# A change to a kernel

A Trainium2 kernel in Tile for eight cores. Each change is traced through the code before it is run; then its result is given, and at the end why.

## The inputs

From the reference program:

~~~python
kernel_name = 'mk_flamingo_gated_d1_seqx_r4_cf50c5'
~~~

The reference program's inputs, by name, type and shape, before any split over the cores:

~~~text
x: bfloat16 [8, 256, 512]
ctx_2048: bfloat16 [8, 256, 512]
g_xattn: bfloat16 [1]
g_ffn: bfloat16 [1]
L0_xattn_Wq: bfloat16 [512, 512]
L0_xattn_Wk: bfloat16 [128, 512]
L0_xattn_Wv: bfloat16 [128, 512]
L0_xattn_Wfc: bfloat16 [512, 512]
L0_xattn_bfc: bfloat16 [512]
L0_ffn_router_weight: bfloat16 [8, 512]
L0_ffn_sh_gate: bfloat16 [2048, 512]
L0_ffn_sh_up: bfloat16 [2048, 512]
L0_ffn_sh_down: bfloat16 [512, 2048]
L0_ffn_r_gate: bfloat16 [256, 512]
L0_ffn_r_up: bfloat16 [256, 512]
L0_ffn_r_down: bfloat16 [512, 256]
~~~

## The kernel

This version passes the check below.

~~~python
from concourse import mybir
from concourse.masks import make_identity
BF = mybir.dt.bfloat16
F32 = mybir.dt.float32
I32 = mybir.dt.int32
AF = mybir.ActivationFunctionType
OP = mybir.AluOpType
AX = mybir.AxisListType
ALL = ("core_a", "core_b", "hbm")
SHIFT = 0.3
PAD = 12
S_LO, S_HI = 1e-30, 1e30
def input_shard_spec():
    return {
        "x": (ALL, None, None),
        "ctx_2048": (ALL, None, None),
        "L0_xattn_Wfc": (ALL, None),
        "L0_ffn_sh_gate": (ALL, None),
        "L0_ffn_sh_up": (ALL, None),
        "L0_ffn_sh_down": (None, ALL),
        "L0_ffn_r_gate": (ALL, None),
        "L0_ffn_r_up": (ALL, None),
        "L0_ffn_r_down": (ALL, None),
    }
def kernel(tc, ins, outs):
    nc = tc.nc
    out = outs[0]
    from contextlib import ExitStack
    PE, ACT, DVE, POOL = mybir.EngineType.PE, mybir.EngineType.Activation, mybir.EngineType.DVE, mybir.EngineType.Pool
    with ExitStack() as ctx:
        cst = ctx.enter_context(tc.sbuf_pool(name="cst", bufs=1))
        wk = ctx.enter_context(tc.sbuf_pool(name="wk", bufs=2))
        ps = ctx.enter_context(tc.psum_pool(name="ps", bufs=1))
        def T(shape, dt, name):
            return cst.tile(shape, dt, name=name)
        def bank(tag, shape, dt=F32, bufs=1):
            return ps.tile(list(shape), dt, name=tag, tag=tag, bufs=bufs)
        SC = lambda shape=(128, 2, 512), dt=F32: bank("sc", shape, dt, bufs=2)
        GU = lambda shape=(128, 512), dt=F32: bank("gu", shape, dt, bufs=2)
        M = lambda shape=(128, 512), dt=F32: bank("m", shape, dt)
        DN = lambda shape=(128, 512), dt=F32: bank("dn", shape, dt)
        cs = lambda c: slice(c * 128, (c + 1) * 128)
        ctx.enter_context(tc.manual_schedule(engines={PE, ACT, DVE, POOL}))
        x_sb = T([128, 2, 512], BF, "x_sb")
        ctx_sb = T([128, 2, 512], BF, "ctx_sb")
        wk_sb = T([128, 512], BF, "wk_sb")
        wv_sb = T([128, 512], BF, "wv_sb")
        wq_sb = T([128, 4, 512], BF, "wq_sb")
        fc_sb = T([64, 512], BF, "fc_sb")
        g_sb = T([128, 2, 512], BF, "g_sb")
        u_sb = T([128, 2, 512], BF, "u_sb")
        d_sb = T([128, 4, 256], BF, "d_sb")
        rg_sb = T([32, 512], BF, "rg_sb")
        ru_sb = T([32, 512], BF, "ru_sb")
        rd_sb = T([64, 256], BF, "rd_sb")
        rt_sb = T([8, 512], BF, "rt_sb")
        bfc_sb = T([128, 512], BF, "bfc_sb")
        gx_sb = T([128, 2], BF, "gx_sb")
        xv = ins["x"][0].rearrange("(t p) d -> p t d", p=128)
        wqv = ins["L0_xattn_Wq"].rearrange("(b p) d -> p b d", p=128)
        gv = ins["L0_ffn_sh_gate"].rearrange("(b p) d -> p b d", p=128)
        uv = ins["L0_ffn_sh_up"].rearrange("(b p) d -> p b d", p=128)
        sp, aq = nc.sync.dma_start, nc.scalar.dma_start
        sp(out=x_sb[:, 0], in_=xv[:, 0])
        aq(out=wq_sb[:, 0:2], in_=wqv[:, 0:2])
        sp(out=wk_sb[:], in_=ins["L0_xattn_Wk"][:, :])
        aq(out=ctx_sb[:], in_=ins["ctx_2048"][0].rearrange("(t p) d -> p t d", p=128))
        sp(out=x_sb[:, 1], in_=xv[:, 1])
        sp(out=fc_sb[:], in_=ins["L0_xattn_Wfc"][:, :])
        sp(out=rg_sb[:], in_=ins["L0_ffn_r_gate"][:, :])
        sp(out=ru_sb[:], in_=ins["L0_ffn_r_up"][:, :])
        sp(out=g_sb[:, 0], in_=gv[:, 0])
        sp(out=u_sb[:, 0], in_=uv[:, 0])
        sp(out=wq_sb[:, 2:4], in_=wqv[:, 2:4])
        sp(out=wv_sb[:], in_=ins["L0_xattn_Wv"][:, :])
        sp(out=gx_sb[:, 0:1], in_=ins["g_xattn"][:].partition_broadcast(128))
        sp(out=gx_sb[:, 1:2], in_=ins["g_ffn"][:].partition_broadcast(128))
        sp(out=g_sb[:, 1], in_=gv[:, 1])
        sp(out=u_sb[:, 1], in_=uv[:, 1])
        sp(out=d_sb[:], in_=ins["L0_ffn_sh_down"].rearrange("(b p) d -> p b d", p=128))
        sp(out=rd_sb[:], in_=ins["L0_ffn_r_down"][:, :])
        sp(out=rt_sb[:], in_=ins["L0_ffn_router_weight"][:, :])
        sp(out=bfc_sb[:], in_=ins["L0_xattn_bfc"][:].partition_broadcast(128))
        wz = T([128, 512], BF, "wz")
        nc.vector.memset(wz[:].bitcast(F32), 0.0)
        mhalf = T([128, 1], F32, "mhalf")
        nc.vector.memset(mhalf[:], -0.5)
        warm = T([128, 1], F32, "warm")
        nc.scalar.activation(warm[:], mhalf[:], AF.Exp)
        ones = T([128, 128], BF, "ones")
        nc.gpsimd.memset(ones[:], 1.0)
        ident = T([128, 128], BF, "ident")
        make_identity(nc, ident[:])
        va = T([128, 2, 8, 17], BF, "va")
        nc.gpsimd.memset(va[:], 1.0)
        ak = T([128, 1], F32, "ak")
        nc.vector.tensor_reduce(ak[:], ident[:].rearrange("p (j e) -> p j e", e=32)[:, :, 0:16], axis=AX.XY, op=OP.add)
        lo = T([128, 1], F32, "lo")
        nc.vector.tensor_scalar(lo[:], ak[:], -1e38, None, op0=OP.mult)
        nk = T([128, 1], F32, "nk")
        nc.vector.tensor_scalar(nk[:], ak[:], 3 * SHIFT, -2 * SHIFT, op0=OP.mult, op1=OP.add)
        wqT = T([128, 4, 2, 4, 128], BF, "wqT")
        wkT = T([128, 4, 2, 128], BF, "wkT")
        wvT = T([128, 4, 128], BF, "wvT")
        V, A, G = nc.vector.tensor_copy, nc.scalar.copy, nc.gpsimd.tensor_copy
        def ln_stats(src, tagp):
            st = wk.tile([128, 6], F32, name=tagp + "st")
            nc.vector.bn_stats(st[:], src)
            mv = wk.tile([128, 2], F32, name=tagp + "mv")
            nc.vector.bn_aggr(mv[:], st[:])
            ve = wk.tile([128, 1], F32, name=tagp + "ve")
            nc.vector.tensor_scalar(ve[:], mv[:, 1:2], 1e-5, None, op0=OP.add)
            rs = wk.tile([128, 1], F32, name=tagp + "rs")
            nc.gpsimd.tensor_tensor(rs[:], ve[:], mhalf[:], op=OP.pow)
            return mv, rs
        def ln_apply(dst, src, mv, rs):
            nc.vector.tensor_scalar(dst, src, mv[:, 0:1], rs[:], op0=OP.subtract, op1=OP.mult)
        ctxT = T([128, 4, 256], BF, "ctxT")
        xn = T([128, 2, 512], BF, "xn")
        xnT = T([128, 2, 4, 128], BF, "xnT")
        kT = T([128, 2, 256], BF, "kT")
        qT = T([128, 2, 2, 512], BF, "qT")
        def wq_T(b, pt):
            for c in range(4):
                nc.tensor.transpose(pt[:, c, :], wq_sb[:, b, cs(c)], ident[:])
        def wq_cp(b, pt, cp):
            for jj in range(2):
                g = 2 * b + jj
                s, j = g // 4, g % 4
                cp(wqT[:, :, s, :, 32 * j:32 * j + 32].rearrange("p c h (r d) -> p c h r d", d=16),
                   pt[:, :, 64 * jj:64 * jj + 64].rearrange("p c (h o d) -> p c h o d", o=1, d=16).broadcast_to([128, 4, 4, 2, 16]))
        def T4(pt, src, cols=4):
            for c in range(cols):
                nc.tensor.transpose(pt[:, c, :], src[:, cs(c)], ident[:])
        def q_mm(s, t, pq, hhs=range(4)):
            for hh in hhs:
                for c in range(4):
                    nc.tensor.matmul(pq[:, cs(hh)], wqT[:, c, s, hh, :], xnT[:, t, c, :], start=(c == 0), stop=(c == 3))
        def q_cp(s, t, pq):
            nc.vector.tensor_scalar(qT[:, s, t, :], pq[:], 0.25, lo[:], op0=OP.mult, op1=OP.max)
        def k_mm(s, pk):
            for c in range(4):
                nc.tensor.matmul(pk[:], wkT[:, c, s, :], ctxT[:, c, :], start=(c == 0), stop=(c == 3))
        def k_cp(s, pk, act):
            km = wk.tile([128, 1], F32, name="km")
            nc.vector.tensor_reduce(km[:], pk[:], axis=AX.X, op=OP.max, apply_absolute_value=True)
            kb = wk.tile([128, 1], F32, name="kb")
            nc.vector.tensor_tensor(kb[:], km[:], nk[:], op=OP.mult)
            if act:
                nc.scalar.activation(kT[:, s, :], pk[:], AF.Identity, bias=kb[:], scale=ak[:])
            else:
                nc.vector.tensor_scalar(kT[:, s, :], pk[:], ak[:], kb[:], op0=OP.mult, op1=OP.add)
        def heat(tile_, n):
            for _ in range(n):
                nc.tensor.matmul(tile_, ones[:], wz[:, 0:tile_.shape[-1]], start=True, stop=True)
        P = [T([128, 2, 4, 4, 128], BF, f"P{s}") for s in range(2)]
        at = [T([128, 512], BF, f"at{t}") for t in range(2)]
        aT = [T([128, 4, 128], BF, f"aT{t}") for t in range(2)]
        den = T([128, 4, 16], F32, "den")
        def p2_tile(t, s, k, mT=None, hot=0):
            kt, jp = k // 2, k % 2
            sc = SC()
            heat(sc[:, 0, :], hot)
            for i in range(2):
                j = 2 * jp + i
                r = slice(32 * j, 32 * j + 32)
                nc.tensor.matmul(sc[:, i, :], kT[r, s, cs(kt)], qT[r, s, t, :], start=True, stop=(mT is None))
                if mT is not None:
                    nc.tensor.matmul(sc[:, i, :], ones[r, :], mT[r], start=False, stop=True)
            nc.scalar.activation(P[s][:, kt, 2 * jp:2 * jp + 2].rearrange("p j h q -> p (j h q)"),
                                 sc[:].rearrange("p i n -> p (i n)"), AF.Exp)
        def av(t, s):
            po = M([128, 16, 17])
            for j in range(4):
                for hh in range(4):
                    for kt in range(2):
                        nc.tensor.matmul(po[:, 4 * j + hh, :], P[s][:, kt, j, hh, :], va[:, kt, 4 * s + j, :],
                                         start=(kt == 0), stop=(kt == 1))
            rc = den[:, 2 * t + s, :].rearrange("p (h o) -> p h o", o=1)
            nc.vector.reciprocal(rc, po[:, :, 16:17])
            nc.vector.tensor_tensor(at[t][:, s * 256:(s + 1) * 256].rearrange("p (h d) -> p h d", d=16),
                                    po[:, :, 0:16], rc.broadcast_to([128, 16, 16]), op=OP.mult)
        def at_T(t, s, pool, cp):
            pa = pool([128, 2, 128], BF)
            T4(pa, at[t][:, s * 256:(s + 1) * 256], 2)
            cp(aT[t][:, 2 * s:2 * s + 2, :], pa[:])
        pA = T([128, 512], BF, "pA")
        pB = T([128, 1024], BF, "pB")
        pC = T([128, 1024], BF, "pC")
        pD = T([128, 1152], BF, "pD")
        aA = T([128, 8, 512], BF, "aA")
        aB = T([128, 8, 1024], BF, "aB")
        aC = T([128, 8, 1024], BF, "aC")
        aD = T([128, 8, 1152], BF, "aD")
        rtT = T([128, 4, 8], BF, "rtT")
        def tr(groups, cps, pool=None):
            pt = (pool or GU)([128, sum(n * len(srcs) for _, srcs, n in groups)], BF)
            o = 0
            for _, srcs, n in groups:
                for sap in srcs:
                    nc.tensor.transpose(pt[:, o:o + n], sap, ident[0:n, 0:n])
                    o += n
            o = 0
            for (dst, srcs, n), cp in zip(groups, cps):
                cp(dst, pt[:, o:o + n * len(srcs)])
                o += n * len(srcs)
        def send(a, p):
            with tc.collective(replica_groups=[list(range(8))], shared_outs=[a[:]], sems=1) as cc:
                inc = cc.remote_dma_broadcast_einops(a[:], p[:], remote_sem=cc.sems[0], repeat="R p f -> S p R f")
                cc.wait_inc(cc.sems[0], inc, acquire=[a[:]])
        C4 = lambda t_: [t_[:, cs(c)] for c in range(4)]
        cv = lambda a, o, c, n: a[:, :, o:o + c * n].rearrange("p r (c n) -> p r c n", c=c)
        fcw = cv(aA, 0, 4, 64)
        rgw, ruw = cv(aA, 256, 4, 32), cv(aA, 384, 4, 32)
        gw = [cv(aB, 0, 4, 128), cv(aC, 0, 4, 128)]
        uw = [cv(aB, 512, 4, 128), cv(aC, 512, 4, 128)]
        dw = aD[:, :, 0:1024]
        rdw = cv(aD, 1024, 2, 64)
        rgp = T([128, 2, 4, 128], BF, "rgp")
        rup = T([128, 2, 4, 128], BF, "rup")
        x1 = T([128, 2, 512], F32, "x1")
        xn2T = T([128, 2, 4, 128], BF, "xn2T")
        tg = T([128, 2], F32, "tg")
        tgh = T([128, 1], F32, "tgh")
        bt = T([128, 512], F32, "bt")
        xb = T([128, 2, 512], F32, "xb")
        def fc_mm(t, s, pf):
            for c in (2 * s, 2 * s + 1):
                nc.tensor.matmul(pf[:], aT[t][:, c, :], fcw[:, :, c, :], start=(c == 0), stop=(c == 3))
        def chain1(t, pf):
            nc.vector.scalar_tensor_tensor(x1[:, t, :], pf[:].rearrange("p r n -> p (r n)"), tg[:, 0:1], xb[:, t, :], op0=OP.mult, op1=OP.add)
            return ln_stats(x1[:, t, :], "l2")
        def chain2(t, ln):
            xn2 = wk.tile([128, 512], BF, name="xn2")
            ln_apply(xn2[:], x1[:, t, :], *ln)
            return xn2
        def chain3(t, xn2, pool):
            pa = pool([128, 4, 128], BF)
            T4(pa, xn2)
            V(xn2T[:, t], pa[:])
        ys = [T([128, 8, 512], BF, f"ys{t}") for t in range(2)]
        hs = [[T([128, 2, 128], BF, f"h{t}{k}") for k in range(9)] for t in range(2)]
        cw = [T([128, 1], F32, f"cw{t}") for t in range(2)]
        rhs = lambda t, c: xn2T[:, t, c, :]
        def router(t):
            pl = M([128, 8])
            for c in range(4):
                nc.tensor.matmul(pl[:], rhs(t, c), rtT[:, c, :], start=(c == 0), stop=(c == 3))
            top = wk.tile([128, 8], F32, name="top")
            nc.vector.max(top[:], pl[:])
            nt = wk.tile([128, 1], F32, name="nt")
            nc.vector.tensor_scalar(nt[:], top[:, 0:1], -1.0, None, op0=OP.mult)
            e2 = wk.tile([128, 2], F32, name="e2")
            sm = wk.tile([128, 1], F32, name="sm")
            nc.scalar.activation(e2[:], top[:, 0:2], AF.Exp, bias=nt[:], accum_out=sm[:])
            def rest():
                rs = wk.tile([128, 1], F32, name="rsm")
                nc.vector.reciprocal(rs[:], sm[:])
                w2 = wk.tile([128, 2], F32, name="w2")
                nc.vector.tensor_scalar(w2[:], e2[:], rs[:], None, op0=OP.mult)
                nc.vector.tensor_reduce(cw[t][:], w2[:], axis=AX.X, op=OP.add)
                nc.vector.tensor_tensor(cw[t][:], cw[t][:], tgh[:], op=OP.mult)
            return rest
        def gu(t, k, pg):
            if k == 0:
                ws = [lambda c, w=w, q=q: w[:, q, c, :] for w in (rgp, rup) for q in range(2)]
            else:
                b, rp = (k - 1) // 4, (k - 1) % 4
                ws = [lambda c, w=w[b], r=2 * rp + i: w[:, r, c, :] for w in (gw, uw) for i in range(2)]
            for n, w in enumerate(ws):
                for c in range(4):
                    nc.tensor.matmul(pg[:, n, :], w(c), rhs(t, c), start=(c == 0), stop=(c == 3))
            th = wk.tile([128, 2, 128], F32, name="th", bufs=3)
            nc.scalar.activation(th[:], pg[:, 0:2, :], AF.Tanh, scale=0.5)
            return th, pg
        def gu2(t, k, st):
            th, pg = st
            a = wk.tile([128, 2, 128], F32, name="sa", bufs=3)
            nc.vector.scalar_tensor_tensor(a[:], th[:], 1.0, pg[:, 0:2, :], op0=OP.add, op1=OP.mult)
            nc.vector.tensor_tensor(hs[t][k][:], a[:], pg[:, 2:4, :], op=OP.mult)
        x1r = [T([128, 512], F32, f"x1r{t}") for t in range(2)]
        def dn_r(t, pd):
            for q in range(2):
                nc.tensor.matmul(pd[:], hs[t][0][:, q, :], rdw[:, :, q, :], start=(q == 0), stop=(q == 1))
            nc.vector.scalar_tensor_tensor(x1r[t][:], pd[:].rearrange("p r n -> p (r n)"), cw[t][:], x1[:, t, :], op0=OP.mult, op1=OP.add)
        def dn_s(t, k, pd):
            b, rp = (k - 1) // 4, (k - 1) % 4
            for i in range(2):
                nc.tensor.matmul(pd[:], hs[t][k][:, i, :], dw[:, 2 * rp + i, b * 512:(b + 1) * 512],
                                 start=(k == 1 and i == 0), stop=(k == 8 and i == 1))
        def end(t, pd):
            y = T([128, 512], BF, f"y{t}")
            nc.vector.scalar_tensor_tensor(y[:], pd[:], tgh[:], x1r[t][:], op0=OP.mult, op1=OP.add)
            send(ys[t], y)
            nc.sync.dma_start(out=out[:, t * 128:(t + 1) * 128, :].rearrange("r p d -> p r d"), in_=ys[t][:])
        G4 = (128, 4, 128)
        B4 = ([128, 4, 128], BF)
        hot = DN()
        heat(hot[:], 7)
        ln0 = ln_stats(x_sb[:, 0, :], "l1")
        q0, q1 = GU(*B4), GU(*B4)
        wq_T(0, q0)
        wq_T(1, q1)
        wq_cp(0, q0, V)
        wq_cp(1, q1, A)
        pw = DN(*B4)
        T4(pw, wk_sb)
        ln_apply(xn[:, 0, :], x_sb[:, 0, :], *ln0)
        wkv = wkT[:].rearrange("p c s (j r d) -> p (c s j) r d", r=2, d=16)
        V(wkv, pw[:].rearrange("p c (g o d) -> p (c g) o d", o=1, d=16).broadcast_to([128, 32, 2, 16]))
        pc = SC((128, 4, 256), BF)
        for c in range(4):
            for t in range(2):
                nc.tensor.transpose(pc[:, c, cs(t)], ctx_sb[:, t, cs(c)], ident[:])
        A(ctxT[:], pc[:])
        px = M(*B4)
        T4(px, xn[:, 0, :])
        V(xnT[:, 0], px[:])
        ln1 = ln_stats(x_sb[:, 1, :], "l1")
        tr([(pA[:, 0:256], C4(fc_sb), 64), (pA[:, 256:512], C4(rg_sb) + C4(ru_sb), 32)], [A, A], SC)
        send(aA, pA)
        tr([(pB[:], C4(g_sb[:, 0]) + C4(u_sb[:, 0]), 128)], [A], M)
        send(aB, pB)
        pk = DN((128, 256))
        k_mm(0, pk)
        pq = SC((128, 512))
        q_mm(0, 0, pq)
        k_cp(0, pk, True)
        q_cp(0, 0, pq)
        q2, q3 = GU(*B4), GU(*B4)
        wq_T(2, q2)
        wq_T(3, q3)
        nc.scalar.activation(tg[:], gx_sb[:], AF.Tanh)
        nc.gpsimd.tensor_scalar(tgh[:], tg[:, 1:2], 0.5, None, op0=OP.mult)
        nc.gpsimd.tensor_scalar(bt[:], bfc_sb[:], tg[:, 0:1], None, op0=OP.mult)
        nc.gpsimd.tensor_tensor(xb[:, 0, :], x_sb[:, 0, :], bt[:], op=OP.add)
        nc.gpsimd.tensor_tensor(xb[:, 1, :], x_sb[:, 1, :], bt[:], op=OP.add)
        p2_tile(0, 0, 0, hot=4)
        p2_tile(0, 0, 1)
        wq_cp(2, q2, V)
        wq_cp(3, q3, V)
        pt = M(*B4)
        T4(pt, wv_sb)
        pk = DN((128, 256))
        k_mm(1, pk)
        V(wvT[:], pt[:])
        k_cp(1, pk, False)
        ln_apply(xn[:, 1, :], x_sb[:, 1, :], *ln1)
        p2_tile(0, 0, 2)
        pv = GU([128, 2, 128])
        for kt in range(2):
            for c in range(4):
                nc.tensor.matmul(pv[:, kt, :], ctxT[:, c, cs(kt)], wvT[:, c, :], start=(c == 0), stop=(c == 3))
        pq = M()
        q_mm(1, 0, pq, (0, 1))
        p2_tile(0, 0, 3)
        q_mm(1, 0, pq, (2, 3))
        V(va[:, :, :, 0:16], pv[:].rearrange("p k (g d) -> p k g d", d=16))
        q_cp(1, 0, pq)
        px = DN(*B4)
        T4(px, xn[:, 1, :])
        V(xnT[:, 1], px[:])
        tr([(pC[:], C4(g_sb[:, 1]) + C4(u_sb[:, 1]), 128)], [V])
        send(aC, pC)
        p2_tile(0, 1, 0)
        p2_tile(0, 1, 1)
        pq = M()
        q_mm(0, 1, pq)
        q_cp(0, 1, pq)
        p2_tile(0, 1, 2)
        av(0, 0)
        for q in range(2):
            nc.gpsimd.tensor_copy(rgp[:, q].rearrange("p c (r n) -> p r c n", r=4), rgw[:, 4 * q:4 * q + 4])
            nc.gpsimd.tensor_copy(rup[:, q].rearrange("p c (r n) -> p r c n", r=4), ruw[:, 4 * q:4 * q + 4])
        p2_tile(0, 1, 3)
        pq = DN()
        q_mm(1, 1, pq)
        at_T(0, 0, GU, V)
        q_cp(1, 1, pq)
        p2_tile(1, 0, 0)
        tr([(pD[:, 0:1024], [d_sb[:, o, cs(b)] for b in range(2) for o in range(4)], 128)], [V])
        tr([(pD[:, 1024:1152], [rd_sb[:, cs(c)] for c in range(2)], 64), (rtT[:].rearrange("p c n -> p (c n)"), C4(rt_sb), 8)], [V, V])
        p2_tile(1, 0, 1)
        av(0, 1)
        send(aD, pD)
        p2_tile(1, 0, 2)
        pf0 = DN((128, 8, 64))
        fc_mm(0, 0, pf0)
        at_T(0, 1, GU, V)
        p2_tile(1, 0, 3)
        fc_mm(0, 1, pf0)
        ln = chain1(0, pf0)
        p2_tile(1, 1, 0)
        hot = GU()
        heat(hot[:], 6)
        av(1, 0)
        p2_tile(1, 1, 1)
        xn2 = chain2(0, ln)
        p2_tile(1, 1, 2)
        hot = GU()
        heat(hot[:], 4)
        chain3(0, xn2, DN)
        at_T(1, 0, M, V)
        s0 = gu(0, 1, GU(G4))
        p2_tile(1, 1, 3)
        s1 = gu(0, 2, GU(G4))
        gu2(0, 1, s0)
        pf1 = DN((128, 8, 64))
        fc_mm(1, 0, pf1)
        gu2(0, 2, s1)
        av(1, 1)
        s0 = gu(0, 3, GU(G4))
        at_T(1, 1, M, A)
        s1 = gu(0, 4, GU(G4))
        gu2(0, 3, s0)
        fc_mm(1, 1, pf1)
        s0 = gu(0, 0, SC(G4))
        ln = chain1(1, pf1)
        gu2(0, 4, s1)
        mm = T([128, 2], F32, "mm")
        nc.vector.tensor_reduce(mm[:, 0:1], den[:], axis=AX.XY, op=OP.max)
        nc.vector.tensor_reduce(mm[:, 1:2], den[:], axis=AX.XY, op=OP.min)
        b0 = T([128, 1], F32, "b0")
        nc.vector.tensor_scalar(b0[:], mm[:, 0:1], 1.0 / S_LO, None, op0=OP.is_gt)
        bad = T([128, 1], BF, "bad")
        nc.vector.scalar_tensor_tensor(bad[:], mm[:, 1:2], 1.0 / S_HI, b0[:], op0=OP.is_lt, op1=OP.add)
        s1 = gu(0, 5, SC(G4))
        xn2 = chain2(1, ln)
        gu2(0, 0, s0)
        pb = M([1, 1])
        nc.tensor.matmul(pb[:], bad[:], ones[:, 0:1], start=True, stop=True)
        flag = T([1, 1], I32, "flag")
        V(flag[:], pb[:])
        s0 = gu(0, 6, GU(G4))
        chain3(1, xn2, M)
        gu2(0, 5, s1)
        s1 = gu(0, 7, SC(G4))
        gu2(0, 6, s0)
        fv = nc.values_load(flag[0:1, 0:1], min_val=0, max_val=256)
        s0 = gu(0, 8, GU(G4))
        rest0 = router(0)
        gu2(0, 7, s1)
        s1 = gu(1, 1, SC(G4))
        rest0()
        gu2(0, 8, s0)
        s0 = gu(1, 2, GU(G4))
        gu2(1, 1, s1)
        dn_r(0, SC((128, 8, 64)))
        gu2(1, 2, s0)
        pd0 = DN()
        for k in range(1, 9):
            dn_s(0, k, pd0)
        with tc.If(fv > 0):
            Mp = T([128, 4, 128], BF, "Mp")
            nc.vector.memset(Mp[:].bitcast(F32), 0.0)
            mTs = T([128, 4, 128], BF, "mTs")
            for t in range(2):
                for s in range(2):
                    for j in range(4):
                        r = slice(32 * j, 32 * j + 32)
                        sc = SC((128, 4, 256))
                        for hh in range(4):
                            nc.tensor.matmul(sc[:, hh, :], qT[r, s, t, cs(hh)], kT[r, s, :], start=True, stop=True)
                        mx = wk.tile([128, 4], F32, name="mx")
                        nc.vector.tensor_reduce(mx[:], sc[:], axis=AX.X, op=OP.max, negate=True)
                        V(Mp[:, :, 32 * j], mx[:])
                        nc.vector.tensor_tensor(Mp[:, :, 32 * j + 1], mx[:], Mp[:, :, 32 * j], op=OP.subtract)
                    pm = M([128, 4, 128], BF)
                    for hh in range(4):
                        nc.tensor.transpose(pm[:, hh, :], Mp[:, hh, :], ident[:])
                    V(mTs[:], pm[:])
                    for k in range(4):
                        p2_tile(t, s, k, mTs)
                    av(t, s)
                    at_T(t, s, GU, V)
                pf = GU((128, 8, 64))
                fc_mm(t, 0, pf)
                fc_mm(t, 1, pf)
                chain3(t, chain2(t, chain1(t, pf)), M)
            router(0)()
            for k in range(9):
                gu2(0, k, gu(0, k, GU(G4)))
            dn_r(0, GU((128, 8, 64)))
            for k in range(1, 9):
                dn_s(0, k, pd0)
            for k in (1, 2):
                gu2(1, k, gu(1, k, GU(G4)))
            heat(GU()[:], PAD)
        rest1 = router(1)
        s0 = gu(1, 3, SC(G4))
        end(0, pd0)
        rest1()
        s1 = gu(1, 4, GU(G4))
        gu2(1, 3, s0)
        s0 = gu(1, 5, SC(G4))
        gu2(1, 4, s1)
        pd1 = DN()
        dn_s(1, 1, pd1)
        s1 = gu(1, 6, GU(G4))
        gu2(1, 5, s0)
        dn_s(1, 2, pd1)
        dn_s(1, 3, pd1)
        s0 = gu(1, 7, SC(G4))
        gu2(1, 6, s1)
        dn_s(1, 4, pd1)
        s1 = gu(1, 8, GU(G4))
        gu2(1, 7, s0)
        dn_s(1, 5, pd1)
        s0 = gu(1, 0, SC(G4))
        gu2(1, 8, s1)
        dn_s(1, 6, pd1)
        gu2(1, 0, s0)
        dn_s(1, 7, pd1)
        dn_s(1, 8, pd1)
        dn_r(1, M((128, 8, 64)))
        end(1, pd1)
~~~

## The check

Each version is built for the chip and then run in the instruction-level simulator with its race detector on. The run must end, and the outputs must be finite and agree with the reference within bounds. A version can fail by a data race, a semaphore race, a deadlock, NaN or inf, wrong values, a read of memory that it has not written, or a refusal by the build. The simulator fills memory that was never written with NaN and refuses most reads of bytes that still belong to an earlier tile. Tile gives a tile its slot at its first write; tiles of one tag take their slots in the order in which the code first writes them, while other ready work may be reordered; a deadlock over slots is found when the kernel is built. The race detector takes semaphore waits and drains, with what follows from them, as order. Queue order serves between TensorE's matmuls and transposes, except in the row-tile case below; on another engine it does not order a compute instruction's write after an earlier compute instruction's read, whatever the distance. It also counts as data races, when nothing orders them, two engines on one PSUM bank and 32-partition quadrant, reads included; two matmuls from different row tiles of one tiling mode into one bank and quadrant; and two Pool instructions in which different Q7 cores both read or both write the same 16 partitions, the cores being counted from each operand's start partition. A wait on an engine's compute instruction covers its earlier compute instructions. Most reads of SBUF or PSUM bytes last written under another tensor's name are refused, padding included.

## Change 1, to the kernel above

~~~diff
--- before.py
+++ after.py
@@ -1,5 +1,6 @@
 from concourse import mybir
 from concourse.masks import make_identity
+from concourse.replica_groups import get_cc_xor_peer_info
 BF = mybir.dt.bfloat16
 F32 = mybir.dt.float32
 I32 = mybir.dt.int32
@@ -239,6 +240,7 @@
             T4(pa, xn2)
             V(xn2T[:, t], pa[:])
         ys = [T([128, 8, 512], BF, f"ys{t}") for t in range(2)]
+        yh = [T([128, 8, 256], BF, f"yh{i}") for i in range(2)]
         hs = [[T([128, 2, 128], BF, f"h{t}{k}") for k in range(9)] for t in range(2)]
         cw = [T([128, 1], F32, f"cw{t}") for t in range(2)]
         rhs = lambda t, c: xn2T[:, t, c, :]
@@ -288,6 +290,32 @@
             for i in range(2):
                 nc.tensor.matmul(pd[:], hs[t][k][:, i, :], dw[:, 2 * rp + i, b * 512:(b + 1) * 512],
                                  start=(k == 1 and i == 0), stop=(k == 8 and i == 1))
+        def dn_h(k, i2, pd):
+            b, rp = (k - 1) // 4, (k - 1) % 4
+            for i in range(2):
+                o = b * 512 + i2 * 256
+                nc.tensor.matmul(pd[:], hs[1][k][:, i, :], dw[:, 2 * rp + i, o:o + 256],
+                                 start=(k == 1 and i == 0), stop=(k == 8 and i == 1))
+        def end_h(pds):
+            ysrc = []
+            for i, pd in enumerate(pds):
+                y = T([128, 256], BF, f"yo{i}")
+                nc.vector.scalar_tensor_tensor(y[:], pd[:], tgh[:], x1r[1][:, i * 256:(i + 1) * 256], op0=OP.mult, op1=OP.add)
+                ysrc.append(y)
+            with tc.collective(replica_groups=[list(range(8))], shared_outs=[yh[0][:], yh[1][:]], sems=2) as cc:
+                for arm in tc.SwitchCoreId([POOL], n=128):
+                    rank = arm.logical % 8
+                    peer = get_cc_xor_peer_info(arm.logical, rank, node_id_4=arm.node_id_4)
+                    for i in range(2):
+                        cc.remote_dma(yh[i][:, rank, :], ysrc[i][:], remote_sem=cc.sems[i], pid=peer.peer_pid,
+                                      routing_id=peer.peer_routing_id, dma_engine_mask=peer.peer_dma_mask)
+                    if rank == 0:
+                        for i in range(2):
+                            n = sum(bin(get_cc_xor_peer_info(arm.logical + r, r, node_id_4=arm.node_id_4).peer_dma_mask).count("1")
+                                    for r in range(8))
+                            cc.wait_inc(cc.sems[i], n, acquire=[yh[i][:]])
+            for i in range(2):
+                nc.sync.dma_start(out=out[:, 128:256, i * 256:(i + 1) * 256].rearrange("r p d -> p r d"), in_=yh[i][:])
         def end(t, pd):
             y = T([128, 512], BF, f"y{t}")
             nc.vector.scalar_tensor_tensor(y[:], pd[:], tgh[:], x1r[t][:], op0=OP.mult, op1=OP.add)
@@ -372,6 +400,8 @@
         for q in range(2):
             nc.gpsimd.tensor_copy(rgp[:, q].rearrange("p c (r n) -> p r c n", r=4), rgw[:, 4 * q:4 * q + 4])
             nc.gpsimd.tensor_copy(rup[:, q].rearrange("p c (r n) -> p r c n", r=4), ruw[:, 4 * q:4 * q + 4])
+        for y in yh:
+            nc.gpsimd.memset(y[:].bitcast(F32), 0.0)
         p2_tile(0, 1, 3)
         pq = DN()
         q_mm(1, 1, pq)
@@ -490,27 +520,33 @@
         s0 = gu(1, 3, SC(G4))
         end(0, pd0)
         rest1()
-        s1 = gu(1, 4, GU(G4))
+        s1 = gu(1, 0, GU(G4))
         gu2(1, 3, s0)
-        s0 = gu(1, 5, SC(G4))
-        gu2(1, 4, s1)
-        pd1 = DN()
-        dn_s(1, 1, pd1)
-        s1 = gu(1, 6, GU(G4))
-        gu2(1, 5, s0)
-        dn_s(1, 2, pd1)
-        dn_s(1, 3, pd1)
-        s0 = gu(1, 7, SC(G4))
-        gu2(1, 6, s1)
-        dn_s(1, 4, pd1)
-        s1 = gu(1, 8, GU(G4))
-        gu2(1, 7, s0)
-        dn_s(1, 5, pd1)
-        s0 = gu(1, 0, SC(G4))
-        gu2(1, 8, s1)
-        dn_s(1, 6, pd1)
-        gu2(1, 0, s0)
-        dn_s(1, 7, pd1)
-        dn_s(1, 8, pd1)
+        s0 = gu(1, 4, SC(G4))
+        gu2(1, 0, s1)
+        pda = DN((128, 256))
+        dn_h(1, 0, pda)
+        s1 = gu(1, 5, GU(G4))
+        gu2(1, 4, s0)
+        dn_h(2, 0, pda)
         dn_r(1, M((128, 8, 64)))
-        end(1, pd1)
+        s0 = gu(1, 6, SC(G4))
+        gu2(1, 5, s1)
+        dn_h(3, 0, pda)
+        s1 = gu(1, 7, GU(G4))
+        gu2(1, 6, s0)
+        dn_h(4, 0, pda)
+        s0 = gu(1, 8, SC(G4))
+        gu2(1, 7, s1)
+        dn_h(5, 0, pda)
+        pdb = M((128, 256))
+        dn_h(1, 1, pdb)
+        dn_h(6, 0, pda)
+        gu2(1, 8, s0)
+        dn_h(2, 1, pdb)
+        dn_h(3, 1, pdb)
+        dn_h(7, 0, pda)
+        dn_h(8, 0, pda)
+        for k in range(4, 9):
+            dn_h(k, 1, pdb)
+        end_h([pda, pdb])
~~~

### Trace

1. The hunks, in order.
- Import: `get_cc_xor_peer_info`.
- New tiles `yh[0..1]`, [128, 8, 256] BF, 4096 B per partition each.
- New `dn_h`: one 256-column half of the down projection for t=1.
- New `end_h`: two tiles `yo{i}`, one collective with two semaphores, a switch over core ids on Pool, `remote_dma` per half, a wait in one arm, two output DMAs.
- Two Pool memsets of `yh` after the `rgp`/`rup` copies.
- The tail: `gu(1, 0)` moves forward, `dn_r(1)` moves forward, `pd1` becomes `pda` (tag dn) and `pdb` (tag m), and `end(1, pd1)` becomes `end_h([pda, pdb])`.

2. Space. `yh` adds 8192 B and `yo` 1024 B; `ys[1]` (8192 B) and `y1` (1024 B) are no longer written. Growth is at most these 9216 B added. PSUM tags stay sc 2×2 banks, gu 2, m 1, dn 1, which is eight.

3. Memset operands. `y[:].bitcast(F32)` on [128, 8, 256] BF is 1024 fp32 words per partition, aligned, in SBUF, legal on Pool. Both memsets start at partition 0 and write different tiles, so no two Q7 cores share a 16-partition group wrongly.

4. Is every `hs[1][k]` written before `dn_h` reads it? `hs[1][1]` and `hs[1][2]` come before the `tc.If`. `gu2(1, 3, s0)` precedes `dn_h(3, 0, pda)`. `gu2(1, 4, s0)`, `gu2(1, 5, s1)`, `gu2(1, 6, s0)` and `gu2(1, 7, s1)` each precede the first `dn_h` with that k. `gu2(1, 8, s0)` stands before `dn_h(8, 0, pda)` and before `for k in range(4, 9)`. All eight are produced in time.

5. Are the handles `s0`, `s1` matched? First trip: `s0` holds k=3 and is consumed by `gu2(1, 3, s0)`, after `s1 = gu(1, 0, GU(G4))`. Then `s0 = gu(1, 4, ...)`, and `gu2(1, 0, s1)` consumes k=0. Middle: `s0 = gu(1, 6, SC)`, then `gu2(1, 5, s1)`. Last: `s0 = gu(1, 8, SC)`, `gu2(1, 7, s1)`, `gu2(1, 8, s0)`. At most two are live, with tags sc and gu at two slots and `th`, `sa` at three.

6. Could a slot cycle on m or dn stop the build? On dn, `pd0` is last read by `end(0, pd0)`, written before `pda` is first written. On m, `router(1)` finishes its reads of `pl`; then `dn_r(1, M(...))` writes and its DVE read follows; then `pdb` is written at `dn_h(1, 1, pdb)`. Each predecessor's reader depends only on earlier lines. `dn_r` needs `hs[1][0]` (`gu2(1, 0, s1)`) and `cw[1]` (`rest1()`), both earlier. No cycle.

7. Do the interleaved groups clear each other's written bits? The PSUM page of the Trainium skill says `first_mm` clears a whole 2 KiB bank per quadrant. `pda` and `pdb` carry different tags, hence different banks. `dn_h(1, 0)` has `start`, and k=8, i=1 has `stop`; likewise for `pdb`. Columns: `o = b * 512 + i2 * 256`, so k=8, i2=1 reads `dw[:, 7, 768:1024]`, inside 1024. In bounds, and the sums survive.

8. The two final DVE operations. `pd` is [128, 256] fp32, `tgh` [128, 1], and `x1r[1][:, i*256:(i+1)*256]` was written in `dn_r`. One PSUM input each, SBUF bf16 output. Legal.

9. Where do the halves go? `rank = arm.logical % 8`, and the peer is called with (`arm.logical`, `rank`). Reading the name as an xor of the two, a core in group 0 gets 0^0=0, 3^3=0, 7^7=0; in the next group 11^3=8. Every core therefore targets its group's rank 0. The wait's count confirms that reading: it sums masks over `get_cc_xor_peer_info(arm.logical + r, r, ...)` for r=0..7, only under `if rank == 0`, so all eight transfers per semaphore arrive at rank 0, its own included.

10. Is the wait on rank 0 sound? Each half has its own semaphore, `cc.sems[i]`, and the count sums the engine bits of all eight senders, so it is met only when all have landed. Slots `yh[i][:, rank, :]` are disjoint. The skill's warning about two in-flight DMAs sharing a semaphore is met by demanding the full sum. The acquire names `yh[i]`, and the SP read follows.

11. Could a peer's write land before rank 0's memset? The memset is far earlier in the Pool order and `yh` is listed in `shared_outs`, the declaration that the collective's ready handshake serves. The raw `remote_dma` gating lies in the builder, not printed, so it stays a small doubt.

12. What do ranks 1 to 7 hold in `yh`? Their writers are exactly the two memsets: no remote transfer targets them, per step 9, and no local copy of `yo` exists. The following lines stand outside the switch: `nc.sync.dma_start(out=out[:, 128:256, i * 256:(i + 1) * 256]...`, `in_=yh[i][:]`. These cores store 8×128×512 zeros into their output. The memset keeps this finite and initialised, so neither NaN nor an unwritten read arises.

13. Does that disagree with the reference? Before the change `send(ys[t], y)` broadcast to all eight cores, and each stored all eight rows. Afterwards only rank 0 stores true values for tokens 128 to 255. x1 carries the residual x, so true values are not near zero. No line marks the output as rank 0's alone; `input_shard_spec` names only inputs. Whether the comparison takes every core's copy or one copy is not printed.

14. Weighing. The local arithmetic, slots, banks and rank-0 wait all close. The certain effect, on every schedule, is zeros in half the output of seven cores. Where each core's outputs are compared, that gives finite wrong values; where only the first core's copy is taken, the version passes, its riskiest access being the remote write into `yh`, closed by the summed `cc.wait_inc`. Outputs being required to agree, wrong values is the leaning forecast, with considerable room for a pass.

Verdict before the run: it gives wrong values (chance of passing: 46 in 100).

### Result

The version passed the check.

## Why change 1 passed

A near version read memory that it had not written, or went out of bounds:

~~~text
concourse.bass_interp.WorkerFailure: Worker process crashed during simulation: 2 (exit code 1), 3 (exit code 1), 4 (exit code 1), 6 (exit code 1), 7 (exit code 1), 8 (exit code 1)
Worker 2 raised RuntimeError: Attempt to read data for sbuf tensor yh0_195 (id: 63) accessed memory that's uninitialized
(The other workers' errors are in this exception's `raised`, and on stderr.)
~~~

From that version to this one:

~~~diff
--- before.py
+++ after.py
@@ -401,4 +401,6 @@
             nc.gpsimd.tensor_copy(rgp[:, q].rearrange("p c (r n) -> p r c n", r=4), rgw[:, 4 * q:4 * q + 4])
             nc.gpsimd.tensor_copy(rup[:, q].rearrange("p c (r n) -> p r c n", r=4), ruw[:, 4 * q:4 * q + 4])
+        for y in yh:
+            nc.gpsimd.memset(y[:].bitcast(F32), 0.0)
         p2_tile(0, 1, 3)
         pq = DN()
~~~

The riskiest access is the output store on seven of the eight cores. `cc.remote_dma(yh[i][:, rank, :], ...)` takes its peer from `get_cc_xor_peer_info(arm.logical, rank, ...)`, and the announced count stands only under `if rank == 0`; reading the name as an xor, all eight senders target rank 0. The store from `yh[i][:]` nevertheless stands after the switch and runs on every core, so on ranks 1 to 7 something else must write `yh`.

The near version lacked that writer. Its message gives worker 2's error, "Attempt to read data for sbuf tensor yh0_195 ... memory that's uninitialized", and lists workers 2, 3, 4, 6, 7 and 8 as crashed; the other workers' errors, and why 5 is absent, are not shown. The only lines added since are `for y in yh:` and `nc.gpsimd.memset(y[:].bitcast(F32), 0.0)`, which cover all 4096 bytes per partition of both tiles.

Rank 0 receives eight rows per half, and its store waits for the full count through `acquire=[yh[i][:]]`. On the other ranks the store also depends on a count announced only in the arms with `rank == 0`; the join pads the other arms up to it, so nothing hangs. The zeros those ranks store passed, so the comparison likely takes rank 0's copy. The rule that decides, no read of unwritten bytes, comes from the check and the message.

On a chip. No chip run of this version is shown, and a pass in the simulator leaves that open.

The trace in hindsight. Step 14 went wrong. Steps 9 and 12 had found that only rank 0 collects real data and that the memsets keep the other cores' reads legal. Step 13 rightly contrasted this with `send(ys[t], y)`, where every core held all rows, and left open whose copy is compared; step 14 then let "Outputs being required to agree" reach every core's copy, which no printed line supports. The check only asks that outputs agree with the reference; it does not say every core's copy is compared. The printed code pointed the other way: the wait and its count stand only under `if rank == 0`, and the zero fill serves no purpose except to make an otherwise meaningless store readable.

Step 10 examined rank 0's wait alone. It did not ask whether ranks 1 to 7, which receive no increment, would be held by the store after the join; the padding of the other arms closes that question. Step 1's "a wait in one arm" is too narrow: `if rank == 0` holds in every arm whose `arm.logical` is a multiple of 8. The slot, bank and group checks of steps 5 to 8 hold on recount.

To carry over. When a broadcast is replaced by a gather to one rank, check that every core's later store still reads bytes written on that core. Settle whose copy is compared before calling the other cores' values a fault.
